# A change to a kernel

A Trainium2 kernel in raw Bass. Each change is traced through the code before it is run; then its result is given, and at the end why.

## The inputs

From the reference program:

~~~python
kernel_name = 'mk_hybrid_d1_jaxref_r8_7645d6'
~~~

The reference program's inputs, by name, type and shape:

~~~text
L0_attn_a_x: float32 [8, 256, 128]
L0_attn_a_Wq: float32 [128, 128]
L0_attn_a_Wk: float32 [128, 128]
L0_attn_a_Wv: float32 [128, 128]
L0_attn_a_Wo: float32 [128, 128]
L0_attn_b_qkv_w: float32 [384, 128]
L0_attn_b_qkv_b: float32 [384]
L0_attn_b_proj_w: float32 [128, 128]
L0_attn_b_proj_b: float32 [128]
L0_ffn_router_w: float32 [64, 128]
L0_ffn_e_bias: float32 [64]
L0_ffn_Wg: float32 [64, 128, 64]
L0_ffn_Wu: float32 [64, 128, 64]
L0_ffn_Wd: float32 [64, 64, 128]
L0_ffn_SWg: float32 [128, 128]
L0_ffn_SWu: float32 [128, 128]
L0_ffn_SWd: float32 [128, 128]
~~~

## The kernel

This version passes the check below. Parts that the changes do not touch are left out, as marked.

~~~python
from contextlib import ExitStack
import concourse.bass as bass
from concourse import mybir
F32 = mybir.dt.float32
F32R = mybir.dt.float32r
ALU = mybir.AluOpType
ACT = mybir.ActivationFunctionType
AX_X = mybir.AxisListType.X
P = 128
B, N = 8, 256
T = B * N
TILES = T // P
H, HD = 16, 8
E, I = 64, 64
PAIRS = E // 2
GROUPS = 4
GT = T // GROUPS
GTILES = GT // P
LT = 2 * GTILES
UNITS = H // 2
CHUNKS = H // 4
MT = N // P
# ... lines 23 to 34 left out
SCALE_B = HD ** -0.5
# ... lines 36 to 48 left out
def hybrid(nc, x, consts, wA, wB, bqk, brow, rwT, wexp, out):
# ... lines 50 to 53 left out
    with ctx:
        def keep(name, shape, dt=F32):
            return ctx.enter_context(nc.sbuf_tensor(name, shape, dt))
        X = keep("X", [P, TILES, P])
# ... lines 58 to 68 left out
        rstd = [keep(f"rstd{g}", [P, GTILES]) for g in range(GROUPS)]
# ... lines 70 to 74 left out
        ident = cst[:, 0:P]
        ps = ctx.enter_context(nc.psum_tensor("ps", [P, 8 * 512], F32))
        def bank(n, k=1):
            return ps[:, 512 * n:512 * (n + k)]
# ... lines 79 to 119 left out
        with ExitStack() as late:
# ... lines 121 to 130 left out
            with ExitStack() as att_b:
# ... lines 132 to 156 left out
                b_otok = [sb_(f"b_otok{g}", [P, 4, P]) for g in range(2)]
                b_oT = [sb_(f"b_oT{g}", [P, 4 * P]) for g in range(2)]
            with ExitStack() as ffn:
                def sb(name, shape, dt=F32):
                    return ffn.enter_context(nc.sbuf_tensor(name, shape, dt))
                xh = sb("xh", [P, T], F32R)
# ... lines 163 to 167 left out
                cT = [sb(f"cT{g}", [E, GT]) for g in range(2)]
                with ExitStack() as rtr:
# ... lines 170 to 178 left out
                    f_xn = [sr(f"f_xn{g}", [P, GTILES, P]) for g in range(GROUPS)]
                    f_xT = [sr(f"f_xT{g}", [P, GT]) for g in range(GROUPS)]
                    f_off = [sr(f"f_off{g}", [P, GTILES]) for g in range(GROUPS)]
# ... lines 182 to 209 left out
        s_phase = sem("phase_done")
# ... lines 211 to 247 left out
        s_on = sem("o_normalised")
        s_oT = sem("oT_in_psum")
        s_oTs = sem("oT_ready")
        s_wo = sem("projection_in_psum")
        s_ores = sem("attention_added")
# ... lines 253 to 273 left out
        s_fstat = sem("f_stats_ready")
        s_fstd = sem("f_std_ready")
        s_foff = sem("f_offsets_ready")
        s_boff = sem("b_offsets_ready")
        s_fxn = sem("f_xn_ready")
        s_fxnT = sem("f_xnT_in_psum")
        s_fxT = sem("f_xT_ready")
        s_xh = sem("x_high_ready")
        s_ch = sem("coefT_ready")
        s_lg = sem("logits_in_psum")
        s_sc = sem("scores_ready")
# ... lines 285 to 306 left out
        def meet(eng, n):
            eng.sem_inc(s_phase, 1)
            eng.wait_ge(s_phase, 5 * n)
        def lap(f, i, g):
            return GROUPS * f + 2 * i + g + 1
        def group(i, g, width=GT):
            return bass.ds(i * (2 * width) + g * width, width)
# ... lines 314 to 320 left out
        def _(sp):
            x_tiles = x.rearrange("b (m p) d -> p (b m) d", p=P)
            def load_x(g):
                tiles = slice(g * GTILES, (g + 1) * GTILES)
                sp.dma_start(X[:, tiles, :], x_tiles[:, tiles, :]).then_inc(s_x[g], 16)
# ... lines 326 to 332 left out
            sp.dma_start(eb_s[:, :], brow[0:1, 2 * P:2 * P + E].broadcast_to([P, E])).then_inc(s_in, 16)
# ... lines 334 to 347 left out
            def store_coefs(f):
                for i in range(GROUPS // 2):
                    for g in range(2):
                        sp.wait_ge(s_ch, lap(f, i, g) + CR_GRP)
                        sp.dma_start(c_d[:, group(i, g)], cT[g][:, :]).then_inc(s_cst[g], 16)
# ... lines 353 to 356 left out
            for s in range(2):
                sp.sem_inc(s_cst[s], CR_SCR)
# ... lines 359 to 368 left out
            sp.sem_inc(s_phase, 1)
            store_coefs(0)
            sp.wait_ge(s_phase, 5 * 2)
# ... lines 372 to 375 left out
            sp.sem_inc(s_phase, 1)
            store_coefs(1)
            sp.wait_ge(s_phase, 5 * 5)
            experts_phase(1)
            out_tiles = out.rearrange("b (m p) d -> p (b m) d", p=P)
            for c in range(FF_STEPS):
                sp.wait_ge(s_res, FF_STEPS + c + 1)
                tiles = slice(c * GTILES, (c + 1) * GTILES)
                sp.dma_start(out_tiles[:, tiles, :], X[:, tiles, :]).then_inc(s_out, 16)
            sp.wait_ge(s_out, 16 * FF_STEPS)
        @block.tensor
        def _(pe):
            def mm(o, l, r, start=True, stop=True, **kw):
                return pe.matmul(o, l, r, start=start, stop=stop, **kw)
# ... lines 390 to 398 left out
            def project_a(g):
# ... lines 400 to 406 left out
                mm(bank(2), wn[:, P:2 * P], xT[g % 2][:, :]).then_inc(s_qk, 1)
# ... lines 408 to 465 left out
            def select_gq(g):
                pe.wait_ge(s_outL, 4 * g + 3)
                mm(bank(4), gqs[:, :], tabT[0][:, :]).then_inc(s_selL, 1)
# ... lines 469 to 521 left out
            def o_token_major(s):
                pe.wait_ge(s_ev, s + 1)
                if s >= 1:
                    pe.wait_ge(s_ores, s)
# ... lines 526 to 529 left out
            def o_transposed(s):
                pe.wait_ge(s_on, s + 1)
# ... lines 532 to 534 left out
            def o_projected(s):
                pe.wait_ge(s_oTs, s + 1)
# ... lines 537 to 539 left out
            def samples_a():
                diff(0)
                recip(0)
                for s in range(B + 2):
                    for u in range(UNITS):
                        U = s * UNITS + u
# ... lines 546 to 566 left out
            def rope_tables():
                pe.wait_ge(s_perm, 1)
                pe.wait_ge(s_xh, lap(0, 1, 0))
                mm(bank(0), perm[:, 0, :], rope_in[:, 0:GT])
                mm(bank(2), perm[:, 0, :], rope_in[:, GT:2 * GT])
                for r in range(2):
                    last = mm(bank(4)[:, 2 * r:2 * r + 2], perm[:, r, :], bqk_s[:, :])
                last.then_inc(s_nat, 1)
            def xn_transposed_b(g):
# ... lines 576 to 578 left out
                for t in range(GTILES):
                    last = pe.transpose(bank(2)[:, t * P:(t + 1) * P], b_xn[g % 2][:, t, :], ident)
                last.then_inc(s_xnT, 1)
            def project_b(g):
# ... lines 583 to 585 left out
                mm(bank(1), w2[:, 0, 0, :], b_xT[g % 2][:, :])
                mm(bank(2), w2[:, 0, 1, :], b_xT[g % 2][:, :]).then_inc(s_p1, 1)
                if g >= 1:
                    pe.wait_ge(s_u, 2 * g)
                mm(bank(3), w2[:, 1, 0, :], b_xT[g % 2][:, :])
                mm(bank(0), w2[:, 1, 1, :], b_xT[g % 2][:, :]).then_inc(s_p2, 1)
            def values_b(g):
                pe.wait_ge(s_u, 2 * g + 1)
                for t in range(GTILES):
                    last = mm(bank(1)[:, t * P:(t + 1) * P], b_xT[g % 2][:, t * P:(t + 1) * P], wv_b[:, :])
# ... lines 596 to 624 left out
            def b_score_step(U, nt, i):
                s, c, j0 = U // UNITS, U % UNITS // 2, 2 * (U % 2)
                return mm(bank(i)[:, nt * N:(nt + 1) * N], b_qt[rows(j0 + i), c, tok(s, nt * P, P)],
                          b_kt[rows(j0 + i), c, tok(s)], tile_position=(32 * (j0 + i), 0))
            def b_shifted_step(U, mt, i):
                s, c, j0 = U // UNITS, U % UNITS // 2, 2 * (U % 2)
                return mm(bank(2 + 2 * (U % 2) + i)[:, mt * N:(mt + 1) * N], b_kt[rows(j0 + i), c, tok(s, mt * P, P)],
                          q2[s % 2][rows(j0 + i), c, :], tile_position=(32 * (j0 + i), 0))
            def b_tiles(U, V):
                shifted, scores = 0 <= U < B * UNITS, V < B * UNITS
# ... lines 635 to 644 left out
                for i in range(2):
                    if scores and V >= 1:
                        pe.wait_ge(s_mx, 2 * (V - 1) + i + 1)
                    for half in range(MT):
                        if scores:
# ... lines 650 to 656 left out
            def b_max_transposed(s):
# ... lines 658 to 660 left out
                for nt in range(MT):
                    last = pe.transpose(bank(7)[:, nt * P:(nt + 1) * P], mtok[:, nt, :].bitcast(F32), ident)
                last.then_inc(s_mT, 1)
            def b_max_selected(s, half):
# ... lines 665 to 668 left out
                for c in range(2):
                    last = mm(bank(7)[:, c * N:(c + 1) * N], mxs[:, 2 * half + c, :], mxT[:, :])
                last.then_inc(s_mq, 1)
            def b_max_step(V):
# ... lines 673 to 675 left out
                elif V >= UNITS and at in (1, 2):
                    b_max_selected(s, at - 1)
            def pv_b(C, half):
                s, c = C // CHUNKS, C % CHUNKS
# ... lines 680 to 682 left out
                last = pv(b_vt, s, c, wr[:, C % CHUNKS, :], bank(6)[:, c % 2 * N:(c % 2 + 1) * N], (half,))
                if half == MT - 1:
                    last.then_inc(s_bpv, 1)
            def samples_b():
# ... lines 687 to 689 left out
                for U in range(B * UNITS + 3):
                    V = U + AHEAD
                    b_tiles(U, V)
                    if U >= 3:
                        pv_b((U - 3) // 2, (U - 3) % 2)
                    if V < (B + 1) * UNITS:
                        b_max_step(V)
            def o_of_b():
                def token_major(c, half):
# ... lines 699 to 763 stand in the diff
                coefs_transposed(f, 1)
                pe.wait_ge(s_z, f + 1)
                pe.wait_ge(s_ch, lap(f, 0, 1) + CR_GRP)
                if f == 0:
                    pe.wait_ge(s_natc, 1)
                for c in range(FF_STEPS):
                    mm(bank(c), zr[:, 0:P], zr[:, :], start=True, stop=False, skip_group_check=True)
            def experts(f):
# ... lines 772 to 774 left out
                def y(m, slot, side):
                    pe.wait_ge(s_hl, m + (1 + CR_HL))
                    ring = 2 * (slot % 2) + side
                    for k in range(2):
                        cols = slice(k * FF_TOK, (k + 1) * FF_TOK)
                        hi, lo = hh[ring][:, cols], hl[ring][:, cols]
                        for l, rhs in ((whi[slot], hi), (whi[slot], lo), (wlo[slot], hi)):
                            last = mm(bank(2 * side + k), l[:, 2 * P:3 * P], rhs, start=False, stop=False,
                                      skip_group_check=True)
                    last.then_inc(s_yd, 1)
                def gate_up(n, slot, chunk, first):
                    cols = slice(chunk * FF_TOK, (chunk + 1) * FF_TOK)
                    hi, lo = whi[slot], wlo[slot]
                    for b, read, done in ((0, s_sg, s_g), (1, s_h1, s_u_)):
                        if not first:
                            pe.wait_ge(read, n - 1)
                        for k, (l, r) in enumerate(((hi, xh), (hi, xl), (lo, xh))):
                            last = mm(bank(4 + 2 * (chunk % 2) + b), l[:, b * P:(b + 1) * P], r[:, cols],
# ... lines 793 to 806 left out
                for c in range(FF_STEPS):
                    pe.wait_ge(s_yT, FF_STEPS * f + c + 1)
                    for j in range(GTILES):
                        last = pe.transpose(bank(4 + c)[:, j * P:(j + 1) * P],
                                            yT[:, (c * GTILES + j) * P:(c * GTILES + j + 1) * P], ident)
                    last.then_inc(s_yP, 1)
                pe.wait_ge(s_yP, FF_STEPS * (f + 1))
            pe.sem_inc(s_yd, CR_YD)
# ... lines 815 to 817 left out
            meet(pe, 1)
            samples_a()
            prepare_f(0)
            pe.wait_ge(s_cT, GROUPS)
            meet(pe, 2)
            experts(0)
            meet(pe, 3)
# ... lines 825 to 831 stand in the diff
            experts(1)
        @block.scalar
        def _(act):
            st = Steps(act, s_act)
            def norm_std(stage, g):
                act.wait_ge(s_stat, GROUPS * stage + g + 1)
                act.activation(std[g][:, :], mv[g][:, :, 1], ACT.Sqrt, bias=eps_s[:, 0:1]).then_inc(s_std, 1)
            def xT_a(g):
                act.wait_ge(s_xnT, g + 1)
                act.activation(xT[g % 2][:, :], bank(side(g)), ACT.Copy).then_inc(s_xT, 1)
            def squares_a(g):
# ... lines 843 to 846 left out
                act.activation(sqk[:, :], bank(2), ACT.Square, scale=-0.5).then_inc(s_sq, 1)
            def highs_a(g):
                act.activation(qh[g % 2][:, :], bank(1), ACT.Copy)
                act.activation(kh[g % 2][:, :], bank(2), ACT.Copy).then_inc(s_hi, 1)
            def values_a(g):
# ... lines 852 to 854 left out
                act.activation(vt[:, g * GTILES:(g + 1) * GTILES, 0:H * VH]
                               .rearrange("p t (h c) -> p t h c", c=VH)[:, :, :, 0:HD],
                               bank(3 - side(g)).rearrange("p (t h d) -> p t h d", t=GTILES, d=HD), ACT.Copy
                               ).then_inc(s_vc, 1)
            def select_a(g, more):
# ... lines 860 to 863 left out
                act.activation(tabT[0][:, :], bank(4), ACT.Copy).then_inc(s_tq, 1)
# ... lines 865 to 867 left out
                act.activation(qt[:, 0:2, gtok(g)], left, ACT.Identity, bias=qbias[:, 0:1]).then_inc(s_outL, 1)
# ... lines 869 to 871 left out
                act.activation(kt[:, 0:2, gtok(g)], left, ACT.Identity, bias=kbias[:, 0:1]).then_inc(s_outL, 1)
# ... lines 873 to 875 left out
                act.activation(gk[:, 0:2, gtok(g)], left, ACT.Copy).then_inc(s_outL, 1)
                act.wait_ge(s_selL, 4 * g + 4)
                act.activation(gq[:, gtok(g)], bank(4), ACT.Copy).then_inc(s_outL, 1)
# ... lines 879 to 889 left out
            def samples_a():
                def logs(C, scale, bias, power):
                    w = rr[:, C % RR, :]
                    act.wait_ge(s_S, C + 1)
                    if bias is None:
                        st.do(act.activation(w, w, ACT.Ln))
                    else:
                        st.do(act.activation(w, w, ACT.Ln, scale=scale, bias=bias))
                    st.sync()
                    act.activation(w, w, ACT.Exp, scale=power).then_inc(s_W, 1)
                for half in range(2 * B):
# ... lines 901 to 905 left out
                    act.activation(e, xr[:, even % XR, :], ACT.Sqrt, bias=one_c[:, 0:1])
# ... lines 907 to 909 left out
                    if half == 2 * B - 1:
                        for g in range(3):
                            f_norm_std(0, g)
# ... lines 913 to 916 left out
                logs(CHUNKS * B - 1, 2.0, one_c[:, 0:1], -1.0)
            def rope_tables():
                act.wait_ge(s_nat, 1)
                act.wait_ge(s_sgn, 1)
                act.activation(cos_s[:, :], bank(0), ACT.Copy)
                act.activation(sin_s[:, :], bank(2), ACT.Copy, scale=sgn[:, 0:1])
                act.activation(b2[:, :, :], bank(4)[:, 0:4].rearrange("p (r k) -> p r k", k=2), ACT.Copy
                               ).then_inc(s_natc, 1)
            def norm_apply_b(g):
# ... lines 926 to 928 left out
                for j in range(GTILES):
                    last = act.activation(b_xn[g % 2][:, j, :], X[:, g * GTILES + j, :], ACT.Identity,
                                          bias=b_off[g][:, j:j + 1], scale=rstd[g][:, j:j + 1])
                last.then_inc(s_xn, 1)
            def xT_b(g):
                act.wait_ge(s_xnT, GROUPS + g + 1)
                act.activation(b_xT[g % 2][:, :], bank(2), ACT.Copy).then_inc(s_xT, 1)
            def highs_b(g):
                for k, hi in enumerate((b_qh, b_kh)):
                    act.wait_ge(s_rope, 2 * g + k + 1)
                    last = act.activation(hi[g % 2][:, :], rope[k][:, :], ACT.Copy)
                last.then_inc(s_hi, 1)
            def select_q_b(g):
                act.wait_ge(s_selL, 4 * GROUPS + 2 * g + 1)
                act.activation(b_qt[:, 0:2, gtok(g)], bank(4, 2).rearrange("p (c n) -> p c n", c=2), ACT.Copy
                               ).then_inc(s_outL, 1)
            def select_k_b(g):
                act.wait_ge(s_selL, 4 * GROUPS + 2 * g + 2)
                act.activation(b_kt[:, 0:2, gtok(g)], bank(4, 2).rearrange("p (c n) -> p c n", c=2), ACT.Identity,
                               bias=kbias[:, 0:1]).then_inc(s_outL, 1)
            def prepare_b():
                norm_std(1, 0)
                act.wait_ge(s_phase, 5 * 3)
# ... lines 952 to 966 left out
            def samples_b():
                def copy_out(n):
                    s, c = n // 2, n % 2 * 2
                    act.wait_ge(s_bpv, 2 * (n + 1))
                    act.activation(o_all[:, c:c + 2, tok(s)], bank(6).rearrange("p (c n) -> p c n", c=2), ACT.Copy
                                   ).then_inc(s_bev, 1)
                for U in range(B * UNITS + 3):
                    C = U // 2
                    if U < B * UNITS:
                        act.wait_ge(s_s2, U + 1)
                        if C >= CHUNKS:
                            act.wait_ge(s_bpv, C - CHUNKS + 1)
                        act.activation(wr[:, C % CHUNKS, U % 2 * UC:(U % 2 + 1) * UC], bank(2 + 2 * (U % 2), 2), ACT.Exp,
                                       scale=SCALE_B).then_inc(s_e, 1)
                    if U >= 6 and U % 4 == 2:
                        copy_out((U - 6) // 4)
# ... lines 983 to 1016 stand in the diff
                    f_norm_std(f, 3)
                    act.wait_ge(s_fxn, 2)
                    f_norm_apply(f, 1)
# ... lines 1020 to 1031 stand in the diff
                if f == 0:
                    rope_tables()
                coef_copies(f, 1)
            def experts(f):
                s0 = (PAIRS + 1) * FF_STEPS * f
                def silu(n, c, sg_used):
                    act.wait_ge(s_g, n + 1)
# ... lines 1039 to 1041 left out
                def high(m, ring):
                    act.wait_ge(s_h, m + (1 + CR_H))
                    act.wait_ge(s_yd, m + (CR_YD - 3))
                    act.activation(hh[ring][:, :], hf[ring % 2][:, :], ACT.Copy).then_inc(s_hh, 1)
# ... lines 1046 to 1060 left out
                for c in range(FF_STEPS):
                    act.wait_ge(s_yd, end - 1 + c // 2 + CR_YD)
                    act.activation(yT[:, c * FF_TOK:(c + 1) * FF_TOK], bank(c), ACT.Copy).then_inc(s_yT, 1)
                act.wait_ge(s_yT, FF_STEPS * (f + 1))
            act.sem_inc(s_ch, CR_GRP)
            prepare_a()
            act.wait_ge(s_outL, 4 * GROUPS)
            meet(act, 1)
            samples_a()
            prepare_f(0)
            act.wait_ge(s_ch, GROUPS + CR_GRP)
            meet(act, 2)
            experts(0)
            act.sem_inc(s_phase, 1)
            prepare_b()
# ... lines 1076 to 1082 stand in the diff
            experts(1)
        @block.gpsimd
        def _(pool):
            def natural(w):
                return w.rearrange("p (u g d) -> p g d u", g=2, d=HD)
            def stacked(w):
                return w.rearrange("p (g d u) -> p g d u", g=2, d=HD)
            def selectors():
# ... lines 1091 to 1095 left out
                of_q = ident.rearrange("p (c j r) -> p j c r", c=4, j=4)
# ... lines 1097 to 1104 left out
                of_k = ident.rearrange("p (c j r) -> p c j r", c=4, j=4)
# ... lines 1106 to 1128 left out
            def samples_a():
                for C in range(CHUNKS * B):
                    pool.wait_ge(s_R, C + 1)
                    pool.tensor_tensor(rr[:, C % RR, :], xr[:, C % XR, :], rr[:, C % RR, :], ALU.add).then_inc(s_S, 1)
            def rope_weights():
# ... lines 1134 to 1136 left out
                pool.tensor_copy(natural(perm[:, 0, :]), stacked(ident)).then_inc(s_pool, 1)
# ... lines 1138 to 1149 left out
            def prepare_b():
# ... lines 1151 to 1153 left out
                for g in range(GROUPS):
                    for k in range(2):
# ... lines 1156 to 1159 left out
                        pool.tensor_tensor(rope[k][:, :], u1[k][:, :], u2[k][:, :], ALU.add).then_inc(s_rope, 1)
                pool.wait_ge(s_pool, 4)
                to_m = mxs[:, :, :].rearrange("p c (j r) -> p c j r", r=32)[:, :, :, 24:26]
                of_m = ident.rearrange("p (j x) -> p j x", x=32)[:, :, 0:8].rearrange("p j (c e) -> p c j e", e=2)
                pool.tensor_copy(to_m, of_m).then_inc(s_sel, 1)
            def samples_b():
                xb = X[:, :, :]
                pool.wait_ge(s_q2, 4)
                pool.tensor_tensor(xb, xb, pb_s[:, :].unsqueeze(1).broadcast_to([P, TILES, P]), ALU.add
                                   ).then_inc(s_pbx, 1)
            def split(raw, slot, n, loaded):
                pool.wait_ge(s_wl[raw], loaded)
                pool.sem_inc(s_mark, 1)
                pool.tensor_copy(whi[slot][:, :], wraw[raw][:, :]).then_inc(s_whi, 1)
                pool.wait_ge(s_whi, n)
                pool.tensor_tensor(wlo[slot][:, :], wraw[raw][:, :], whi[slot][:, :],
# ... lines 1176 to 1188 left out
            pool.sem_inc(s_ws, CR_WS)
# ... lines 1190 to 1192 left out
            meet(pool, 1)
            samples_a()
            pool.wait_ge(s_S, CHUNKS * B)
# ... lines 1196 to 1198 left out
            meet(pool, 2)
            experts(0)
            meet(pool, 3)
# ... lines 1202 to 1204 left out
            meet(pool, 4)
            prepare_experts(1)
            pool.wait_ge(s_ws, PAIRS + 2 + CR_WS)
            meet(pool, 5)
            experts(1)
        @block.vector
        def _(dve):
            st = Steps(dve, s_dve)
            def norm_stats(stage, g, done):
                for j in range(GTILES):
                    st.do(dve.bn_stats(stats[g % GROUPS][:, j, :], X[:, g * GTILES + j, :]))
                st.sync()
                for j in range(GTILES):
                    last = dve.bn_aggr(mv[g][:, j, :], stats[g][:, j, :])
                last.then_inc(done, 1)
# ... lines 1220 to 1222 left out
            def norm_apply(g, to, done):
                for j in range(GTILES):
                    last = dve.tensor_scalar(to[:, j, :], X[:, g * GTILES + j, :], mv[g][:, j, 0:1],
                                             rstd[g][:, j:j + 1], ALU.subtract, ALU.mult)
                last.then_inc(done, 1)
            def blocks():
# ... lines 1229 to 1235 left out
                dve.tensor_tensor(qbias[:, :], an[:, 2:3], an[:, 3:4], ALU.add).then_inc(s_blk, 1)
# ... lines 1237 to 1240 left out
            def tables_a(g):
# ... lines 1242 to 1247 left out
                st.do(dve.tensor_scalar(an[:, :], nrm, -1.0, 1.0, ALU.mult, ALU.add))
# ... lines 1249 to 1267 left out
            def select_a(g, more):
# ... lines 1269 to 1272 left out
                dve.tensor_scalar(qt[:, 2:4, gtok(g)], right, qbias[:, 0:1], None, ALU.add).then_inc(s_outR, 1)
# ... lines 1274 to 1276 left out
                dve.tensor_scalar(kt[:, 2:4, gtok(g)], right, kbias[:, 0:1], None, ALU.add).then_inc(s_outR, 1)
                dve.wait_ge(s_selR, 3 * g + 3)
                dve.tensor_copy(gk[:, 2:4, gtok(g)], right).then_inc(s_outR, 1)
            def prepare_a():
                dve.wait_ge(s_x[0], 16)
                norm_stats(0, 0, s_stat)
                norm_scale(0, 0)
                st.sync()
                norm_apply(0, xn[0], s_xn)
                blocks()
                for g in range(1, GROUPS):
                    dve.wait_ge(s_x[g], 16)
                    norm_stats(0, g, s_stat)
# ... lines 1290 to 1292 left out
                norm_apply(1, xn[1], s_xn)
                lows_a(0)
                tables_a(0)
                for g in range(GROUPS):
                    if g + 2 < GROUPS:
                        dve.wait_ge(s_xnT, g + 1)
                        norm_apply(g + 2, xn[g % 2], s_xn)
# ... lines 1300 to 1310 left out
            def route_bests(f, i):
                dve.wait_ge(s_sc, lap(f, i, 1))
                step(dve.tensor_tensor(sfc[:, :, :], sc[i][:, :, :],
                                       eb_s[:, :].unsqueeze(1).broadcast_to([P, LT, E]), ALU.add))
# ... lines 1315 to 1317 left out
            def route_groups(f, i):
# ... lines 1319 to 1324 left out
                step(dve.tensor_tensor(gs[:, :, 0:8], top[2][:, :, :].rearrange("p (t k) e -> p t (k e)", k=8),
                                       second[2][:, :, :].rearrange("p (t k) e -> p t (k e)", k=8), ALU.add))
# ... lines 1327 to 1330 left out
            def route_experts(f, i):
# ... lines 1332 to 1334 left out
                step(dve.tensor_scalar(mk[:, :, :], mk[:, :, :], 0.0, None, ALU.add))
# ... lines 1336 to 1338 left out
                step(dve.tensor_reduce(wsum[:, :], wsel[:, :, :], AX_X, ALU.add))
                step(dve.tensor_scalar(wsum[:, :], wsum[:, :], 1e-20, None, ALU.add))
                step(dve.reciprocal(wrec[:, :], wsum[:, :]))
                if i == 1:
                    dve.wait_ge(s_cT, lap(f, 0, 1))
                dve.scalar_tensor_tensor(coef[:, :, :], wsel[:, :, :], ROUTE_SCALE,
                                         wrec[:, :].unsqueeze(2).broadcast_to([P, LT, E]),
# ... lines 1346 to 1348 left out
            def lows(f, i):
                for g in range(2):
                    dve.wait_ge(s_xh, lap(f, i, g))
                    st.do(dve.tensor_tensor(xl[:, group(i, g)], f_xT[2 * i + g][:, :], xh[:, group(i, g)],
                                            ALU.subtract))
            def f_offset(f, g):
                dve.wait_ge(s_fstd, GROUPS * f + g + 1)
                st.do(dve.reciprocal(rstd[g][:, :], std[g][:, :]))
                st.sync()
                dve.scalar_tensor_tensor(f_off[g][:, :], mv[g][:, :, 0], -1.0, rstd[g][:, :],
                                         ALU.mult, ALU.mult).then_inc(s_foff, 1)
            def f_apply_here(g):
                norm_apply(g, f_xn[g], s_fxn)
            def f_copies_here(g):
                dve.wait_ge(s_fxnT, g + 1)
                dve.tensor_copy(f_xT[g][:, :], bank(2 * g)).then_inc(s_fxT, 1)
                dve.tensor_copy(xh[:, group(0, g)], bank(2 * g)).then_inc(s_xh, 1)
                dve.wait_ge(s_fxT, g + 1)
                dve.wait_ge(s_xh, g + 1)
                st.do(dve.tensor_tensor(xl[:, group(0, g)], f_xT[g][:, :], xh[:, group(0, g)], ALU.subtract))
            def rope_signs():
                first = ident.rearrange("p (h d) -> p h d", d=HD)[:, :, 0:HD // 2]
                st.do(dve.tensor_reduce(halves[:, :], first, AX_X, ALU.add))
                st.sync()
                st.do(dve.tensor_reduce(sgn[:, :], halves[:, :], AX_X, ALU.add))
                st.sync()
                dve.tensor_scalar(sgn[:, :], sgn[:, :], -2.0, 1.0, ALU.mult, ALU.add).then_inc(s_sgn, 1)
# ... lines 1376 to 1385 stand in the diff
                    route_groups(f, 0)
                    route_masks(f, 0)
                route_experts(f, 0)
                lows(f, 1)
                route_bests(f, 1)
                route_groups(f, 1)
                route_masks(f, 1)
                route_experts(f, 1)
            def samples_a():
# ... lines 1395 to 1408 left out
                def product(C):
# ... lines 1410 to 1412 left out
                    dve.scalar_tensor_tensor(rr[:, C % RR, :], xr[:, C % XR, :], 1.0, xr[:, C % XR, :],
                                             ALU.add, ALU.mult).then_inc(s_P, 1)
                def copy_out(s):
                    dve.wait_ge(s_pv, CHUNKS * (s + 1))
                    if s >= 1:
                        dve.wait_ge(s_oP, s)
                    dve.tensor_copy(osb[:, :, :], bank(4, 2).rearrange("p (c n) -> p c n", c=CHUNKS)).then_inc(s_ev, 1)
                def normalise(s):
                    dve.wait_ge(s_oP, s + 1)
                    raw = bank(6, 2).rearrange("p (m h x) -> p m h x", m=MT, x=32)
                    st.do(dve.reciprocal(rden[:, :, :], raw[:, :, :, HD]))
# ... lines 1424 to 1426 left out
                    dve.tensor_tensor(otok[:, :, :].rearrange("p m (h d) -> p m h d", d=HD), raw[:, :, :, 0:HD],
                                      rden[:, :, :].unsqueeze(3).broadcast_to([P, MT, H, HD]), ALU.mult
                                      ).then_inc(s_on, 1)
                def transposed(s):
                    dve.wait_ge(s_oT, s + 1)
                    if s >= 1:
                        dve.wait_ge(s_wo, s)
                    dve.tensor_copy(oT[:, :], bank(6)[:, 0:N]).then_inc(s_oTs, 1)
                def residual(s):
                    dve.wait_ge(s_wo, s + 1)
                    xg = X[:, MT * s:MT * (s + 1), :]
                    dve.tensor_tensor(xg, xg, bank(7)[:, 0:N].rearrange("p (m d) -> p m d", d=P), ALU.add
                                      ).then_inc(s_ores, 1)
                for s in range(B):
                    for u in range(UNITS):
                        U = s * UNITS + u
# ... lines 1443 to 1457 left out
                dve.wait_ge(s_ores, B - 2)
                for g in range(3):
                    norm_stats(0, g, s_fstat)
                copy_out(B - 2)
                for g in range(3):
                    f_offset(0, g)
# ... lines 1464 to 1478 left out
                dve.wait_ge(s_ores, B)
                norm_stats(0, 3, s_fstat)
                f_offset(0, 3)
            def prepare_b():
                def rope_parts(g):
                    for k in range(2):
# ... lines 1485 to 1487 left out
                        dve.scalar_tensor_tensor(u1[k][:, :], bank(1 + 2 * k), b2[:, 0, k:k + 1], cos_s[:, :],
                                                 ALU.add, ALU.mult)
                        dve.scalar_tensor_tensor(u2[k][:, :], bank((2, 0)[k]), b2[:, 1, k:k + 1], sin_s[:, :],
                                                 ALU.add, ALU.mult).then_inc(s_u, 1)
                def v_biased(g):
# ... lines 1493 to 1495 left out
                    dve.tensor_tensor(b_vt[:, g * GTILES:(g + 1) * GTILES, 0:H * VH]
# ... lines 1497 to 1499 left out
                                      .broadcast_to([P, GTILES, H, HD]), ALU.add).then_inc(s_vc, 1)
# ... lines 1501 to 1509 left out
                def select_k_b(g):
                    dve.wait_ge(s_selR, 3 * GROUPS + 2 * g + 2)
                    dve.tensor_scalar(b_kt[:, 2:4, gtok(g)], bank(6, 2).rearrange("p (c n) -> p c n", c=2),
                                      kbias[:, 0:1], None, ALU.add).then_inc(s_outR, 1)
                dve.wait_ge(s_phase, 5 * 3)
# ... lines 1515 to 1524 left out
            def samples_b():
# ... lines 1526 to 1549 left out
                def shift(s, half):
# ... lines 1551 to 1554 left out
                    dve.tensor_tensor(q2[s % 2][:, cs, :], bank(7).rearrange("p (c n) -> p c n", c=2),
                                      b_qt[:, cs, tok(s)], ALU.add).then_inc(s_q2, 1)
                dve.wait_ge(s_sel, 3)
                for V in range((B + 1) * UNITS):
# ... lines 1559 to 1563 left out
                    if at == UNITS - 1 and V < B * UNITS:
                        max_split(s + 1)
                    elif at == 0 and s >= 0:
                        max_rows(s)
                    elif at in (1, 2) and s >= 0:
                        shift(s, at - 1)
            def o_of_b():
# ... lines 1571 to 1577 stand in the diff
                    if c >= 2:
                        dve.wait_ge(s_oT, B + c - 1)
                    dve.tensor_tensor(b_otok[c % 2][:, :, :].rearrange("p j (r d) -> p r j d", d=HD)
                                      [:, 8 * half:8 * half + 8, :, :], raw[:, :, :, 0:HD],
                                      den.unsqueeze(3).broadcast_to([P, 8, 4, HD]), ALU.mult).then_inc(s_on, 1)
# ... lines 1583 to 1597 stand in the diff
                def gate_up(n, m, c):
                    if c % 2 == 0:
                        dve.wait_ge(s_hl, m + (CR_HL - 1))
                    dve.wait_ge(s_sg, n + 1)
                    dve.wait_ge(s_u_, n + 1)
                    dve.tensor_tensor(hf[c // 2][:, c % 2 * FF_TOK:(c % 2 + 1) * FF_TOK], sg[c % 2][:, :],
                                      bank(5 + 2 * (c % 2)), ALU.mult).then_inc(s_h1, 1)
# ... lines 1605 to 1612 left out
                for side in range(2):
# ... lines 1614 to 1616 left out
                    dve.sem_inc(s_h, 1)
# ... lines 1618 to 1631 left out
                def residual(c):
                    dve.wait_ge(s_yP, FF_STEPS * f + c + 1)
                    xg = X[:, c * GTILES:(c + 1) * GTILES, :]
                    dve.tensor_tensor(xg, xg, bank(4 + c).rearrange("p (t d) -> p t d", d=P),
                                      ALU.add).then_inc(s_res, 1)
# ... lines 1637 to 1642 left out
                dve.sem_inc(s_phase, 1)
                residual(0)
                for c in range(FF_STEPS):
                    dve.wait_ge(s_res, c + 1)
                    norm_stats(1, c, s_stat)
# ... lines 1648 to 1651 left out
                    dve.scalar_tensor_tensor(b_off[c][:, :], mv[c][:, :, 0], -1.0, rstd[c][:, :],
                                             ALU.mult, ALU.mult).then_inc(s_boff, 1)
            dve.sem_inc(s_hl, CR_HL)
            dve.sem_inc(s_h, CR_H)
            dve.memset(eps_s[:, :], 1e-5).then_inc(s_eps, 1)
            prepare_a()
            dve.wait_ge(s_outR, 3 * GROUPS)
            meet(dve, 1)
            samples_a()
            prepare_f(0)
            meet(dve, 2)
            experts(0)
            prepare_b()
# ... lines 1665 to 1671 stand in the diff
_OUTS = [((8, 256, 128), "float32")]
def _feature_order():
    import numpy as np
    g, d, u = (a.ravel() for a in np.meshgrid(np.arange(2), np.arange(HD), np.arange(UNITS), indexing="ij"))
    head = 2 * u + g
    return head * HD + d, head, d
def _constants():
    import numpy as np
# ... lines 1680 to 1730 left out
~~~

## The check

Each version is built for the chip and then run in the instruction-level simulator with its race detector on. The run must end, and the outputs must be finite and agree with the reference within bounds. A version can fail by a data race, a semaphore race, a deadlock, NaN or inf, wrong values, a read of memory that it has not written, or a refusal by the build. The simulator fills memory that was never written with NaN and refuses most reads of bytes that still belong to an earlier tile.

## Change 1, to the kernel above

~~~diff
--- before.py
+++ after.py
@@ -699,65 +699,69 @@
                     if half == 1:
                         pe.wait_ge(s_on, B + 2 * c + 1)
                     elif c >= 2:
-                        pe.wait_ge(s_on, B + 2 * c - 2)
+                        pe.wait_ge(s_ores, B + c - 1)
                     for r in range(8):
-                        last = pe.transpose(bank(4 * (c % 2) + r // 4)[:, r % 4 * P:(r % 4 + 1) * P],
+                        last = pe.transpose(bank(2 * (c % 2) + r // 4)[:, r % 4 * P:(r % 4 + 1) * P],
                                             o_all[:, c, :].rearrange("p (l r) -> p r l", r=16)[:, 8 * half + r, :],
                                             ident)
                     last.then_inc(s_oP, 1)
-                def projected(c):
+                def transposed(c):
                     pe.wait_ge(s_on, B + 2 * c + 2)
                     for j in range(4):
-                        last = pe.transpose(bank(4 * (c % 2) + 2)[:, j * P:(j + 1) * P], b_otok[c % 2][:, j, :], ident)
+                        last = pe.transpose(bank(2 * (c % 2))[:, j * P:(j + 1) * P], b_otok[c % 2][:, j, :], ident)
                     last.then_inc(s_oT, 1)
+                def projected(c):
                     pe.wait_ge(s_oTs, B + c + 1)
-                    if c >= 2:
-                        pe.wait_ge(s_ores, B + c - 1)
                     for j in range(4):
-                        last = mm(bank(4 * (c % 2) + 3)[:, j * P:(j + 1) * P], b_oT[c % 2][:, j * P:(j + 1) * P],
+                        last = mm(bank(2 * (c % 2) + 1)[:, j * P:(j + 1) * P], b_oT[c % 2][:, j * P:(j + 1) * P],
                                   wo_b[:, :])
                     last.then_inc(s_wo, 1)
                 pe.wait_ge(s_bev, 2 * B)
                 for c in range(CHUNKS):
                     token_major(c, 0)
                     if c >= 1:
+                        transposed(c - 1)
                         projected(c - 1)
                     token_major(c, 1)
+                f_transposed(1, 0, 0)
+                transposed(CHUNKS - 1)
+                f_transposed(1, 0, 1)
                 projected(CHUNKS - 1)
-            def spare(i, g):
-                return 4 * i + 2 * g
+                for g in range(2):
+                    logits(1, 0, g)
+            def spare(f, i, g):
+                return 4 * (i if f == 0 else 1 - i) + 2 * g
             def f_transposed(f, i, g):
                 pe.wait_ge(s_fxn, lap(f, i, g))
                 for j in range(GTILES):
-                    last = pe.transpose(bank(spare(i, g))[:, j * P:(j + 1) * P], f_xn[2 * i + g][:, j, :], ident)
+                    last = pe.transpose(bank(spare(f, i, g))[:, j * P:(j + 1) * P], f_xn[2 * i + g][:, j, :], ident)
                 last.then_inc(s_fxnT, 1)
             def logits(f, i, g):
                 pe.wait_ge(s_fxT, lap(f, i, g))
                 for j in range(GTILES):
-                    last = mm(bank(spare(i, g) + 1)[:, j * E:(j + 1) * E], f_xT[2 * i + g][:, j * P:(j + 1) * P],
+                    last = mm(bank(spare(f, i, g) + 1)[:, j * E:(j + 1) * E], f_xT[2 * i + g][:, j * P:(j + 1) * P],
                               rw_s[:, :])
                 last.then_inc(s_lg, 1)
             def coefs_transposed(f, i):
                 pe.wait_ge(s_cf, 2 * f + i + 1)
                 for g in range(2):
                     for j in range(GTILES):
-                        last = pe.transpose(bank(spare(i, g) + 1)[0:E, j * P:(j + 1) * P],
+                        last = pe.transpose(bank(spare(f, i, g) + 1)[0:E, j * P:(j + 1) * P],
                                             coef[:, g * GTILES + j, :], ident)
                     last.then_inc(s_cT, 1)
             def prepare_f(f):
                 if f == 0:
                     pe.wait_ge(s_oTs, B)
                 else:
-                    for g in range(2):
-                        f_transposed(f, 0, g)
-                    for g in range(2):
-                        logits(f, 0, g)
+                    pe.wait_ge(s_ores, B + CHUNKS)
                 for g in range(2):
                     f_transposed(f, 1, g)
                 if f == 0:
                     pe.wait_ge(s_ores, B)
                 for g in range(2):
                     logits(f, 1, g)
+                if f == 1:
+                    pe.wait_ge(s_sc, lap(f, 1, 1))
                 coefs_transposed(f, 0)
                 if f == 0:
                     rope_tables()
@@ -825,7 +829,7 @@
             prepare_b()
             samples_b()
             o_of_b()
-            meet(pe, 4)
+            pe.sem_inc(s_phase, 1)
             prepare_f(1)
             pe.wait_ge(s_cT, 2 * GROUPS)
             meet(pe, 5)
@@ -983,34 +987,44 @@
             def o_of_b():
                 for c in range(CHUNKS):
                     act.wait_ge(s_oT, B + c + 1)
-                    act.activation(b_oT[c % 2][:, :], bank(4 * (c % 2) + 2), ACT.Copy).then_inc(s_oTs, 1)
-            def spare(i, g):
-                return 4 * i + 2 * g
+                    act.activation(b_oT[c % 2][:, :], bank(2 * (c % 2)), ACT.Copy).then_inc(s_oTs, 1)
+                    if c == 1:
+                        f_norm_std(1, 0)
+                    elif c == 2:
+                        f_norm_apply_group(1, 0)
+                        f_norm_std(1, 1)
+                        f_norm_copy_group(1, 0, 0)
+            def spare(f, i, g):
+                return 4 * (i if f == 0 else 1 - i) + 2 * g
             def f_norm_std(f, g):
                 act.wait_ge(s_fstat, GROUPS * f + g + 1)
                 act.activation(std[g][:, :], mv[g][:, :, 1], ACT.Sqrt, bias=eps_s[:, 0:1]).then_inc(s_fstd, 1)
+            def f_norm_apply_group(f, g):
+                act.wait_ge(s_foff, GROUPS * f + g + 1)
+                for j in range(GTILES):
+                    last = act.activation(f_xn[g][:, j, :], X[:, g * GTILES + j, :], ACT.Identity,
+                                          bias=f_off[g][:, j:j + 1], scale=rstd[g][:, j:j + 1])
+                last.then_inc(s_fxn, 1)
             def f_norm_apply(f, i):
                 for g in (2 * i, 2 * i + 1):
-                    act.wait_ge(s_foff, GROUPS * f + g + 1)
-                    for j in range(GTILES):
-                        last = act.activation(f_xn[g][:, j, :], X[:, g * GTILES + j, :], ACT.Identity,
-                                              bias=f_off[g][:, j:j + 1], scale=rstd[g][:, j:j + 1])
-                    last.then_inc(s_fxn, 1)
+                    f_norm_apply_group(f, g)
+            def f_norm_copy_group(f, i, g):
+                act.wait_ge(s_fxnT, lap(f, i, g))
+                act.activation(f_xT[2 * i + g][:, :], bank(spare(f, i, g)), ACT.Copy).then_inc(s_fxT, 1)
+                act.activation(xh[:, group(i, g)], bank(spare(f, i, g)), ACT.Copy).then_inc(s_xh, 1)
             def f_norm_copy(f, i):
                 for g in range(2):
-                    act.wait_ge(s_fxnT, lap(f, i, g))
-                    act.activation(f_xT[2 * i + g][:, :], bank(spare(i, g)), ACT.Copy).then_inc(s_fxT, 1)
-                    act.activation(xh[:, group(i, g)], bank(spare(i, g)), ACT.Copy).then_inc(s_xh, 1)
+                    f_norm_copy_group(f, i, g)
             def scores(f, i):
                 for g in range(2):
                     act.wait_ge(s_lg, lap(f, i, g))
                     act.activation(sc[i][:, g * GTILES:(g + 1) * GTILES, :].rearrange("p t e -> p (t e)"),
-                                   bank(spare(i, g) + 1)[:, 0:GTILES * E], ACT.Sigmoid).then_inc(s_sc, 1)
+                                   bank(spare(f, i, g) + 1)[:, 0:GTILES * E], ACT.Sigmoid).then_inc(s_sc, 1)
             def coef_copies(f, i):
                 for g in range(2):
                     act.wait_ge(s_cT, lap(f, i, g))
                     act.wait_ge(s_cst[g], 16 * (2 * f + i) + CR_SCR)
-                    act.activation(cT[g][:, :], bank(spare(i, g) + 1)[0:E, :], ACT.Copy).then_inc(s_ch, 1)
+                    act.activation(cT[g][:, :], bank(spare(f, i, g) + 1)[0:E, :], ACT.Copy).then_inc(s_ch, 1)
             def prepare_f(f):
                 if f == 0:
                     scores(f, 0)
@@ -1020,12 +1034,12 @@
                     act.wait_ge(s_xh, 2)
                     f_norm_copy(f, 1)
                 else:
-                    for g in range(GROUPS):
+                    f_norm_copy_group(f, 0, 1)
+                    for g in range(2, GROUPS):
                         f_norm_std(f, g)
-                    f_norm_apply(f, 0)
-                    f_norm_copy(f, 0)
+                    scores(f, 0)
+                    act.wait_ge(s_fxn, GROUPS + 2)
                     f_norm_apply(f, 1)
-                    scores(f, 0)
                     f_norm_copy(f, 1)
                 scores(f, 1)
                 coef_copies(f, 0)
@@ -1076,7 +1090,7 @@
             samples_b()
             o_of_b()
             act.wait_ge(s_oTs, B + CHUNKS)
-            meet(act, 4)
+            act.sem_inc(s_phase, 1)
             prepare_f(1)
             act.wait_ge(s_ch, 2 * GROUPS + CR_GRP)
             meet(act, 5)
@@ -1376,10 +1390,7 @@
             def prepare_f(f):
                 if f == 1:
                     marks()
-                    dve.wait_ge(s_ores, B + CHUNKS)
-                    for g in range(GROUPS):
-                        norm_stats(0, g, s_fstat)
-                    for g in range(GROUPS):
+                    for g in range(2, GROUPS):
                         f_offset(f, g)
                     lows(f, 0)
                     route_bests(f, 0)
@@ -1571,7 +1582,7 @@
                 def normalise(c, half):
                     n = 2 * c + half
                     dve.wait_ge(s_oP, B + n + 1)
-                    raw = bank(4 * (c % 2), 2).rearrange("p (r j x) -> p r j x", r=8, x=32)
+                    raw = bank(2 * (c % 2), 2).rearrange("p (r j x) -> p r j x", r=8, x=32)
                     den = b_rden[c % 2][:, 8 * half:8 * half + 8, :]
                     st.do(dve.reciprocal(den, raw[:, :, :, HD]))
                     st.sync()
@@ -1583,15 +1594,30 @@
                 def residual(c):
                     dve.wait_ge(s_wo, B + c + 1)
                     xg = X[:, 4 * c:4 * (c + 1), :]
-                    dve.tensor_tensor(xg, xg, bank(4 * (c % 2) + 3).rearrange("p (t d) -> p t d", d=P), ALU.add
+                    dve.tensor_tensor(xg, xg, bank(2 * (c % 2) + 1).rearrange("p (t d) -> p t d", d=P), ALU.add
                                       ).then_inc(s_ores, 1)
                 dve.wait_ge(s_pbx, 1)
+                def stats_of(g):
+                    dve.wait_ge(s_ores, B + g + 1)
+                    norm_stats(0, g, s_fstat)
                 for c in range(CHUNKS):
                     normalise(c, 0)
+                    if c == 2:
+                        stats_of(0)
+                    elif c == 3:
+                        stats_of(1)
                     if c >= 1:
                         residual(c - 1)
                     normalise(c, 1)
+                    if c == 2:
+                        f_offset(1, 0)
+                f_offset(1, 1)
+                dve.wait_ge(s_fxn, GROUPS + 1)
+                dve.wait_ge(s_foff, GROUPS + 2)
+                norm_apply(1, f_xn[1], s_fxn)
+                stats_of(2)
                 residual(CHUNKS - 1)
+                stats_of(3)
             def experts(f):
                 s0 = (PAIRS + 1) * FF_STEPS * f
                 p0 = FF_PAIRS * f
@@ -1665,7 +1691,7 @@
             samples_b()
             o_of_b()
             dve.wait_ge(s_ores, B + CHUNKS)
-            meet(dve, 4)
+            dve.sem_inc(s_phase, 1)
             prepare_f(1)
             meet(dve, 5)
             experts(1)
~~~

### Trace

1. The hunks in order.
- PE `o_of_b`: banks move from `4*(c%2)+{0..3}` to `2*(c%2)+{0,1}`. `projected` splits into `transposed` and `projected`. The c>=2 wait becomes `s_ores`. `f_transposed(1,0,g)` and `logits(1,0,g)` move in.
- PE `spare(f,i,g)`: for f=1, i=0 uses banks 4..7 and i=1 uses banks 0..3.
- PE `prepare_f(1)`: waits on `s_ores` and on `s_sc`. The tail with `zr` is unchanged.
- PE, ACT and DVE `meet(...,4)` become a bare `sem_inc(s_phase,1)`.
- ACT `o_of_b`: std for groups 0 and 1, apply and copies of group 0. Helpers are split per group, and `prepare_f(1)` is reordered.
- DVE `prepare_f(1)`: loses the stats and offsets 0 and 1. DVE `o_of_b` gains them, plus `norm_apply(1, f_xn[1], s_fxn)`.

2. Banks in `o_of_b`. `token_major(0,0)` writes banks 0,1, and `normalise(0,0)` reads them. `token_major(0,1)` waits `s_on` >= B+1. `transposed(0)` writes bank 0 after `s_on` >= B+2, when both halves are read. `projected(0)` writes bank 1, also after that. For c=2, `token_major(2,0)` reuses banks 0,1: `s_ores` >= B+1 covers `residual(0)` reading bank 1, and `projected(0)` already waited `s_oTs` >= B+1, which covers ACT reading bank 0. For c=3 the same holds with B+2 on banks 2,3. No overlap.

3. SBUF rings. `b_otok[c%2]` is rewritten after `s_oT` >= B+c-1, which is `transposed(c-2)`. `b_oT[c%2]` is rewritten by ACT after `s_oT` >= B+c+1. That transpose comes after `token_major(c,0)`, whose `s_ores` wait implies `projected(c-2)` finished. Closed.

4. Can the new waits form a cycle?
- PE: tm20 (needs residual 0), T1, P1, tm21, tm30 (needs residual 1), T2, P2, tm31, `f_transposed(1,0,0)` (fxn 5), T3, `f_transposed(1,0,1)` (fxn 6), P3, logits (fxT 5, 6).
- DVE: N20, stats 0 (fstat 5), R1, N21, offset 0 (needs fstd 5), N30, stats 1, R2, N31, offset 1 (fstd 6), wait fxn 5, wait foff 6, apply 1 (fxn 6), stats 2, R3, stats 3.
- ACT: copy 1, std 0 (fstat 5), copy 2 (T2), apply 0 (foff 5, gives fxn 5), std 1 (fstat 6), copy group 0 (fxnT 5), copy 3 (T3).
ACT copy 2 needs T2, which needs N21 and residual 1; both precede offset 0 or need only ACT's copy 1. ACT's wait for fxnT 5 needs tm31, which needs N30. T3 needs N31, which needs R2 and hence P2, already fed by copy 2. P3 needs fxn 6, which needs std 1. Then fxT 6 comes from ACT's `f_norm_copy_group(1,0,1)`, after `s_oTs` >= B+4, which is set by its own copy 3. The chain finishes.

5. At f=1 `s_fxn` now has two writers. DVE increments to 6 only after waiting for 5, and ACT waits `GROUPS + 2` = 6 before making 7 and 8. Each value has one meaning. `s_foff` belongs to DVE alone.

6. X. `stats_of(g)` waits `s_ores` >= B+g+1, which is the residual on tiles 4g..4g+3, the same tiles as group g. Later residuals touch other tiles. Closed.

7. The dropped phase-4 waits. `xh`, `f_xn` and `f_xT` are allocated in `ffn`/`rtr` after `att_b` has closed, so they reuse its addresses. ACT writes `f_xn[0]` and `xh` while `o_all`, `b_otok` and `b_oT` may be live. Which offsets overlap depends on left-out declarations, so this stays open. Pool's wait for 20: the fifth increments of PE and DVE both need ACT's work after its own fourth; SP's fourth sits in left-out lines. Open as well.

8. Banks 4..7 at the first `f_transposed(1,0,g)`: banks 4 and 6, logits 5 and 7. PE waited `s_bev` >= 2*B before `o_of_b`. ACT's `s_bev` copies need the last `s_bpv`, which is behind the last `exp` reads of banks 2..5. The last bank 7 reader (`shift`) feeds `q2`, consumed before that. Closed.

9. `prepare_f(1)` on PE. `f_transposed(1,1,g)` writes banks 0 and 2 and `logits(1,1,g)` writes 1 and 3, after `s_ores` >= B+4. `coefs_transposed(1,0)` writes `spare(1,0,g)+1` = banks 5,7, after `s_sc` >= 8, so the earlier scores are read. `coefs_transposed(1,1)` writes `spare(1,1,g)+1` = `4*(1-1)+2g+1` = banks 1,3. Its readers are ACT's `coef_copies(1,1)`, which copy `bank(spare(f, i, g) + 1)[0:E, :]`, again banks 1,3.

10. What follows `coefs_transposed(f, 1)`? The unchanged lines are `pe.wait_ge(s_z, f + 1)`, `pe.wait_ge(s_ch, lap(f, 0, 1) + CR_GRP)`, for f=0 `pe.wait_ge(s_natc, 1)`, and `for c in range(FF_STEPS): mm(bank(c), zr[:, 0:P], zr[:, :], start=True, ...)`. FF_STEPS is 4, since `c * GTILES` with GTILES=4 walks 16 tiles. The zeroing therefore writes whole banks 0..3.
With f=0, coefficients i=0 are in banks 1,3 and i=1 in 5,7. The wait lap(0,0,1)=2 covers the i=0 copies, so the zeroing of banks 1 and 3 is safe.
With f=1, the wait lap(1,0,1)=6 covers copies of i=0 out of banks 5,7. The copies of i=1, laps 7 and 8, read banks 1,3 and are not waited for.

11. Does anything else order those copies before the zeroing? `coef_copies(1,1)` starts only after `s_cT` reaches 7 and 8, set by the PE transposes directly in front of the zero matmuls, and also after `s_cst[g]` >= 16*3 + CR_SCR, the i=0 store DMAs. PE's only other wait is `s_z`; its setter is left out, but `s_z` for f=0 needed no i=1 copy. PE's `meet(pe, 5)` comes after the zeroing. Nothing printed orders PE's writes to `bank(1)` and `bank(3)` against ACT's reads. The Trainium skill's PSUM page says two engines on one bank and quadrant must be kept apart by a semaphore, because the hardware does not arbitrate.

12. The zero matmuls can precede the ACT copies, so `cT` could even receive zeros. The detector meets the unordered pair first.

13. Weighing. The bank ring, the cycle check and the counters hold. The aliasing and the phase count stay open, and the aliasing would also be a data race. The certain fault is the swapped `spare` for f=1, which puts the last coefficients in banks that the accumulator clearing overwrites behind a wait for the wrong lap. The forecast is a data race on PSUM banks 1 and 3.

Verdict before the run: it fails with a data race (chance of passing: 4 in 100).

### Result

The version failed with a semaphore race.

~~~text
SemaphoreRace: DVE (I-7133) increments semaphore 109:phase_done from 22 to 23 and is not ordered after SP (I-192)'s wait for it >= 20, which can be met by Pool (I-5176) (incremented it to 17) and also by this update: on hardware the wait may pass after either.
~~~

## Trying a fix

DVE's update from 22 to 23 is its fifth, in `meet(dve, 5)`; Pool's to 17 is its fourth, in `meet(pool, 4)`. SP's wait for 20, on a left-out line, should count five fourth increments. Change 1 made three fourth meets bare `sem_inc` lines, so PE, ACT and DVE no longer wait for 20 there, and DVE reaches its fifth without waiting for Pool's fourth. Step 7 left this open: needing ACT's work orders ACT's fourth, not Pool's. Pool's own wait for 20 is exposed too. Each of the three needs a wait for 20 before its fifth; placed after `prepare_f(1)`, it keeps the overlap.

Steps 9 to 11 hold as a separate fault: clearing banks 1 and 3 at f=1 must follow `s_ch` lap 8. `lap(f, f, 1)` gives 2, then 8.

~~~diff
--- before.py
+++ after.py
@@ -768,5 +768,5 @@
                 coefs_transposed(f, 1)
                 pe.wait_ge(s_z, f + 1)
-                pe.wait_ge(s_ch, lap(f, 0, 1) + CR_GRP)
+                pe.wait_ge(s_ch, lap(f, f, 1) + CR_GRP)
                 if f == 0:
                     pe.wait_ge(s_natc, 1)
@@ -833,4 +833,5 @@
             prepare_f(1)
             pe.wait_ge(s_cT, 2 * GROUPS)
+            pe.wait_ge(s_phase, 5 * 4)
             meet(pe, 5)
             experts(1)
@@ -1094,4 +1095,5 @@
             prepare_f(1)
             act.wait_ge(s_ch, 2 * GROUPS + CR_GRP)
+            act.wait_ge(s_phase, 5 * 4)
             meet(act, 5)
             experts(1)
@@ -1694,4 +1696,5 @@
             dve.sem_inc(s_phase, 1)
             prepare_f(1)
+            dve.wait_ge(s_phase, 5 * 4)
             meet(dve, 5)
             experts(1)
~~~

Every fifth increment of PE, ACT and DVE now follows all five fourths, so none can stand in for Pool's. No fourth needs a fifth in the printed lines, so the waits should end. The later `s_ch` wait needs ACT's last copies, whose `s_cst` count needs SP's first stores of f=1; SP does not wait for 25 before them. The main risk is the aliasing between `att_b` and `ffn` that step 7 left open. Chance of passing: 77 in 100.

The patched version passed the check.

The run confirms the patch in the simulator, not on a chip; no run tested its hunks apart. It cures the reported fault, and the second one as far as the printed lines show it. "Each of the three needs" is too strong: ACT's fifth already needs SP's first f=1 store, likely behind SP's wait for 20, and PE's now needs ACT's copies. Lap 8 also holds the clearing of banks 0 and 2 behind those copies; the i=1 coefficients could instead go to banks 5 and 7, once the i=0 copies had left them.

## Why change 1 failed

The deciding rule comes from how a counted wait works: an increment that it did not count is safe when ordered after the wait, or after the increments that the wait counted. Before the change, the wait inside each fourth `meet` held every engine's next arrival behind the whole round. The data chain through the router replaced that only for the engines that take part in it.

The second rule concerns PSUM: a write that clears a whole bank must follow the last read of that bank's earlier contents by another engine. Before the change the i=1 coefficients stood outside the cleared banks, so the wait for the i=0 copies was enough.

On a chip the counter could likewise be satisfied by the wrong arrival. Whether data would suffer is unclear. DVE's fifth already follows PE's and ACT's fourth through the router chain, and `s_pbx` covers Pool's residual add, so likely only Pool's or SP's arrival can be replaced. Part of what SP does behind its wait is left out.

The trace in hindsight. Step 7 had the right place and left it open: "the fifth increments of PE and DVE both need ACT's work after its own fourth". That is true, but it tests only ACT. The open question was Pool, whose `meet(pool, 4)` is printed. Comparing the arrivals of different rounds pointed to the race from the printed lines, although the body of `marks()` and parts of the routing are left out.

Step 12 assumed that the PSUM pair would be met first. DVE's fifth arrival follows `route_experts(1, 1)` directly, whereas the zero matmuls need further PE transposes, so the semaphore fault likely comes sooner. Step 13 rested its forecast on the PSUM pair and so named the wrong kind of failure.

The second fault, steps 10 and 11, holds by the printed waits but was not run to a report; the setter of `s_z` is left out, so it is likely rather than shown. The patched version keeps the swapped banks and waits for the last copies before clearing them. The aliasing that step 7 left open brought no report in the run that passed.

To carry over. When a counting barrier is split into an early increment and no wait, check for each engine that its next increment on that counter is ordered after every other engine's arrival of the earlier round, or after each wait that counts that round. A data dependency on one peer does not by itself cover the rest.
